# A change to a kernel

A Trainium2 kernel in raw Bass. Each change is traced through the code before it is run; then its result is given, and at the end why.

## The inputs

The reference program's inputs, by name, type and shape:

~~~text
x: float32 [8, 512, 512]
ctx_1024: float32 [8, 77, 512]
cond_1024: float32 [8, 512]
mask_BxS2_bf1: bool [8, 77]
mask_SxS_bk0: bool [512, 512]
L0_xcond_Wq: float32 [512, 512]
L0_xcond_bq: float32 [512]
L0_xcond_Wkv: float32 [512, 1024]
L0_xcond_bkv: float32 [1024]
L0_xcond_Wp: float32 [512, 512]
L0_xcond_bp: float32 [512]
L0_xcond_Wss_q: float32 [512, 1024]
L0_xcond_bss_q: float32 [1024]
L0_xcond_Wss_kv: float32 [512, 1024]
L0_xcond_bss_kv: float32 [1024]
L1_xcond_adaLN_W: float32 [512, 4608]
L1_xcond_adaLN_b: float32 [4608]
L1_xcond_norm1_w: float32 [512]
L1_xcond_qkv_W: float32 [512, 1536]
L1_xcond_attn_out_W: float32 [512, 512]
L1_xcond_normc_w: float32 [512]
L1_xcond_cq_W: float32 [512, 512]
L1_xcond_ck_W: float32 [512, 512]
L1_xcond_cv_W: float32 [512, 512]
L1_xcond_co_W: float32 [512, 512]
L1_xcond_norm2_w: float32 [512]
L1_xcond_mlp_W1: float32 [512, 2048]
L1_xcond_mlp_b1: float32 [2048]
L1_xcond_mlp_W2: float32 [2048, 512]
L1_xcond_mlp_b2: float32 [512]
~~~

## The kernel

This version passes the check below. Parts that the changes do not touch are left out, as marked.

~~~python
from contextlib import ExitStack
import numpy as np
import concourse.bass as bass
from concourse import mybir
F32 = mybir.dt.float32
F32R = mybir.dt.float32r
BF16 = mybir.dt.bfloat16
U8 = mybir.dt.uint8
ALU = mybir.AluOpType
ACT = mybir.ActivationFunctionType
AX_X = mybir.AxisListType.X
P = 128
B = 8
S = 512
D = 512
L = 77
NH = 16
HD = D // NH
KC = D // P
TT = S // P
HG = P // HD
NG = NH // HG
GL = HG * L
FF = 4 * D
NF = FF // P
EPS = 1e-5
SCALE = float(HD) ** -0.5
BIG = float(np.finfo(np.float32).max)
# ... lines 29 to 34 stand in the diff
        self.per, self.unit, self.base = per, unit, per if base is None else base
    @property
    def credit(self):
        return self.base * self.unit
    def at(self, b, k):
        return (b * self.per + (self.base + k)) * self.unit
PASSED = {}
def wait_apart(eng, sem, value):
    eng.wait_ge(sem, value)
    eng.sem_inc(PASSED[eng.engine], 1)
def one(ap3):
# ... lines 46 to 54 stand in the diff
    pass
def prologue(nc, k):
    with ExitStack() as ctx:
        def sb(name, shape, dt=F32):
            return ctx.enter_context(nc.sbuf_tensor("p_" + name, shape, dt))
        def ps(name):
            return ctx.enter_context(nc.psum_tensor("p_ps_" + name, [P, 512], F32))
        used = []
        def sem(name):
            used.append(ctx.enter_context(nc.semaphore("p_" + name)))
            return used[-1]
        cond = sb("cond", [B, 2, D])
        cond_t = sb("cond_t", [P, 2, KC, 32])
        bias_rows = sb("bias_rows", [P, 4, D])
        mod_rows = sb("mod_rows", [P, 4, D])
        mod_cols = sb("mod_cols", [P, 4, KC, P])
# ... lines 71 to 76 left out
        ctx_raw = sb("ctx_raw", [L, B, D])
        ctx_n = ring[4]
        ctx_nn = sb("ctx_nn", [L, B, D])
        ctx_t = sb("ctx_t", [P, 2, KC, B * L])
        stats = sb("stats", [L, B, 6])
# ... lines 82 to 87 left out
        keys = [sb(f"keys{n}", [P, 4 * L]) for n in range(2)]
        vals = [sb(f"vals{n}", [P, D]) for n in range(2)]
# ... lines 90 to 104 left out
        for w, bias, n, src in (("L0_xcond_Wss_q", "L0_xcond_bss_q", 2, 0), ("L0_xcond_Wss_kv", "L0_xcond_bss_kv", 2, 0),
                                ("L1_xcond_adaLN_W", "L1_xcond_adaLN_b", 9, 1)):
# ... lines 107 to 111 left out
        def _(sp):
            sp.dma_start(cond[:, 1, :], k.ins["cond_1024"]).then_inc(cond_in, 16)
            for n in range(8):
                w, _, c0, _ = blocks[n]
# ... lines 116 to 138 left out
            for layer in range(2):
                for m in range(KC):
                    for half in range(2):
                        sp.wait_ge(k_evac, n + 1)
                        sp.dma_start(k.keys[layer][4 * half:4 * half + 4, m].rearrange("b p t -> p b t"),
                                     keys[n % 2][:, :].rearrange("p (b t) -> p b t", b=4)).then_inc(k_out[n % 2], 16)
# ... lines 145 to 188 left out
        def _(dve):
# ... lines 190 to 233 left out
            for n in range(2 * len(vtiles)):
# ... lines 235 to 238 left out
                if n < len(vtiles):
                    dve.tensor_tensor(vals[n % 2][0:tn, :], acc[2 + n % 2][0:tn, :], bv_rows[0:tn, :], ALU.add).then_inc(v_evac, 1)
                else:
                    dve.tensor_copy(vals[n % 2][0:tn, :], acc[2 + n % 2][0:tn, :]).then_inc(v_evac, 1)
        @block.tensor
        def _(pe):
# ... lines 245 to 249 left out
            last.then_inc(cond_tp, 1)
            pe.wait_ge(cond_td, 1)
            for q in range(4):
# ... lines 253 to 255 left out
                for c in range(KC):
                    for n in mine:
                        r = 32 * (n % 4)
                        last = pe.matmul(acc[q][r:r + 32, :], cond_t[:, blocks[n][3], c, :], ring[n % 8][:, c, :],
                                         start=c == 0, stop=c == KC - 1)
                last.then_inc(rows_mm, 1)
            for q in range(4):
                n = P if q < 3 else 32
                pe.wait_ge(rows_done, q + 1)
                for c in range(KC):
                    last = pe.transpose(tp[q][:, c * P:c * P + n], mod_rows[0:n, q, c * P:(c + 1) * P], k.ident[0:n, 0:n])
                last.then_inc(cols_tp, 1)
            for n in range(16):
                src = ctx_raw if n < 8 else ctx_nn
                c, half = n % 8 // 2, n % 2
# ... lines 271 to 279 left out
                for j in range(4):
                    last = pe.transpose(tp[n % 4][:, j * L:(j + 1) * L], src[:, 4 * half + j, c * P:(c + 1) * P], k.ident[0:L, 0:L])
                last.then_inc(ctx_tp, 1)
# ... lines 283 to 285 left out
            for layer in range(2):
# ... lines 287 to 290 left out
                for i in range(8):
                    n, m, half = layer * 8 + i, i // 2, i % 2
                    if n >= 2:
                        pe.wait_ge(k_evac, n - 1)
                    for c in range(KC):
                        last = pe.matmul(acc[n % 2][:, 0:4 * L], wk[:, c, m * P:(m + 1) * P],
                                         ctx_t[:, 1 - layer, c, 4 * L * half:4 * L * half + 4 * L], start=c == 0, stop=c == KC - 1)
                    last.then_inc(k_mm, 1)
                for t, (t0, tn) in enumerate(vtiles):
                    n = layer * len(vtiles) + t
                    if n >= 2:
                        pe.wait_ge(v_evac, n - 1)
                    for c in range(KC):
                        w = wkv[:, c, D:2 * D] if layer == 0 else cv[:, c, :]
                        last = pe.matmul(acc[2 + n % 2][0:tn, :], ctx_t[:, 1 - layer, c, t0:t0 + tn], w, start=c == 0, stop=c == KC - 1)
                    last.then_inc(v_mm, 1)
        engines.close()
        with nc.Block() as tidy:
            @tidy.sync
            def _(sp):
                for s in used:
                    sp.sem_clear(s)
class Norm:
    def __init__(self, nc, ctx, tag):
        def count(name, per, unit=1):
            return Count(nc, ctx, f"{tag}_{name}", per, unit)
        self.x_in = count("x_in", 1, 16)
        self.stats_done = count("stats_done", TT)
        self.mean_var = count("mean_var", TT)
        self.var_eps_done = count("var_eps_done", 1)
        self.rstd_done = count("rstd_done", 1)
        self.normed = count("normed", TT)
# ... lines 323 to 333 stand in the diff
    wait_apart(pool, nm.mean_var.sem, nm.mean_var.at(n, TT))
    pool.tensor_scalar(bf["var_eps"][:, :], bf["mv"][:, :, 1], EPS, None, ALU.add).then_inc(nm.var_eps_done.sem, 1)
    pool.wait_ge(nm.var_eps_done.sem, nm.var_eps_done.at(n, 1))
    pool.tensor_tensor(bf["rstd"][:, :], bf["var_eps"][:, :], neg_half[:, :], ALU.pow).then_inc(nm.rstd_done.sem, 1)
def norm_apply(dve, nm, bf, n):
    dve.wait_ge(nm.rstd_done.sem, nm.rstd_done.at(n, 1))
    for t in range(TT):
        dve.tensor_scalar(bf["x"][:, t, :], bf["x"][:, t, :], bf["mv"][:, t, 0:1], bf["rstd"][:, t:t + 1],
                          ALU.subtract, ALU.mult).then_inc(nm.normed.sem, 1)
def norm_buffers(sb):
    return {"x": sb("x", [P, TT, D]), "stats": sb("stats", [P, TT, 6]), "mv": sb("mv", [P, TT, 2]),
            "rstd": sb("rstd", [P, TT]), "var_eps": sb("var_eps", [P, TT]), "mod": sb("mod", [P, 2, KC, 1])}
def mod_copy(dve, nm, bf, mod, b, n, used, used_at):
    dve.wait_ge(used.sem, used_at)
    dve.tensor_copy(bf["mod"][:, :, :, :], mod[:, :, :, bass.ds(b, 1)]).then_inc(nm.mod_done.sem, 1)
def split(dve, nm, n, c, full, high, low):
    dve.tensor_copy(high, full).then_inc(nm.high.sem, 1)
    dve.wait_ge(nm.high.sem, nm.high.at(n, c + 1))
    dve.tensor_tensor(low, full, high.bitcast(F32), ALU.subtract).then_inc(nm.low.sem, 1)
class Weights:
# ... lines 354 to 360 left out
        for n, (src, _, _, _) in enumerate(chunks):
# ... lines 362 to 364 left out
    def high(self, act, chunks):
        for n, (_, high, _, scale) in enumerate(chunks):
            act.wait_ge(self.chunk_in[n % 4], 16 * (n // 4 + 1))
            if scale != 1.0:
                act.mul(self.stage[:, n % 4, :], self.stage[:, n % 4, :], scale).then_inc(self.scaled, 1)
                act.wait_ge(self.scaled, 1 + sum(c[3] != 1.0 for c in chunks[:n]))
            act.copy(high, self.stage[:, n % 4, :]).then_inc(self.high_done, 1)
    def low(self, dve, chunks):
        for n, (_, high, low, _) in enumerate(chunks):
            dve.wait_ge(self.high_done, n + 1)
            dve.tensor_tensor(low, self.stage[:, n % 4, :], high.bitcast(F32), ALU.subtract).then_inc(self.low_done, 1)
def weight_chunks(w, cols, high, low, scale=1.0):
    return [(w[c * P:(c + 1) * P, cols], high[:, c, :], low[:, c, :], scale) for c in range(KC)]
class CrossCounts:
    def __init__(self, nc, ctx):
        def count(name, per, unit=1):
            return Count(nc, ctx, f"x_{name}", per, unit)
        self.norm = Norm(nc, ctx, "x")
        self.keys_in = count("keys_in", HG, 16)
        self.vals_in = count("vals_in", 1, 16)
        self.gate_in = count("gate_in", 1, 16)
        self.res_in = count("res_in", 1, 16)
        self.dense_mm = count("dense_mm", 8)
        self.dense_out = count("dense_out", 8)
        self.scored = count("scored", 16)
        self.masked = count("masked", 16)
        self.row_max = count("row_max", 16)
        self.shifted = count("shifted", 16)
        self.exped = count("exped", 16)
        self.summed = count("summed", 16)
        self.inverted = count("inverted", 16)
        self.probs = count("probs", 16)
        self.turned = count("turned", 16)
        self.turned_out = count("turned_out", 16)
        self.attended = count("attended", NG)
        self.att_high = count("att_high", NG)
        self.att_low = count("att_low", NG)
        self.projected = count("projected", TT)
        self.gated = count("gated", TT)
        self.added = count("added", TT)
        self.stored = Count(nc, ctx, "x_stored", 1, 16, base=0)
def cross_phase(nc, k, c, layer, src, dst):
    with ExitStack() as ctx:
        def sb(name, shape, dt=F32):
            return ctx.enter_context(nc.sbuf_tensor(f"x{layer}_" + name, shape, dt))
        def ps(name):
            return ctx.enter_context(nc.psum_tensor(f"x{layer}_ps_" + name, [P, 512], F32))
        off = layer * B
        nm = c.norm
        if layer == 0:
            wq, wo, mod, gate_op = "L0_xcond_Wq", "L0_xcond_Wp", k.mod[0], ALU.add
        else:
            wq, wo, mod, gate_op = "L1_xcond_cq_W", "L1_xcond_co_W", k.mod[2], ALU.mult
# ... lines 418 to 433 stand in the diff
        bq = sb("bq", [P, KC])
        mask = sb("mask", [P, L])
        if layer == 1:
            mask_u8, ctx_mask = sb("mask_u8", [P, B * L], U8), sb("ctx_mask", [P, B * L])
        dense, score_ps, turn_ps = [ps(f"dense{n}") for n in range(2)], [ps(f"score{n}") for n in range(2)], [ps(f"turn{n}") for n in range(2)]
        att_ps, out_ps = ps("att"), ps("out")
        wt = Weights(nc, ctx, f"x{layer}", res)
        bq_in, keys_zeroed, mask_done = (ctx.enter_context(nc.semaphore(f"x{layer}_{x}")) for x in ("bq_in", "keys_zeroed", "mask_done"))
        mask_in = bq_in
        chunks = weight_chunks(k.ins[wq], slice(0, D), wqh, wql) + weight_chunks(k.ins[wo], slice(0, D), woh, wol)
        def heads4(ap):
            return ap.rearrange("p (h t) -> p h t", h=HG)
# ... lines 446 to 479 stand in the diff
                sp.sem_inc(nm.x_in.sem, nm.x_in.credit)
                for q in (c.keys_in, c.vals_in, c.gate_in, c.res_in):
                    sp.sem_inc(q.sem, q.credit)
# ... lines 483 to 493 stand in the diff
                wait_apart(sp, c.attended.sem, c.attended.at(b + off, 0))
                sp.dma_start(vals[:, :], k.vals[layer][bass.ds(b * L, L), :]).then_inc(c.vals_in.sem, 16)
            def load_res(b, first=False):
                if layer == 1:
                    wait_apart(sp, c.gated.sem, c.gated.at(b + off, 0))
                    sp.dma_start(gate[:, :], k.gates[1][bass.ds(b, 1), :].rearrange("o n -> (o n)").partition_broadcast(P)).then_inc(c.gate_in.sem, 16)
                if not (layer == 0 and first):
                    wait_apart(sp, c.stored.sem, c.stored.at(b + off, 0))
                sp.dma_start(res[:, :, :], row(src, b)).then_inc(c.res_in.sem, 16)
            load_x(0)
            wt.load(sp, chunks)
            if layer == 0:
                sp.dma_start(bq[:, :], k.ins["L0_xcond_bq"].rearrange("(c p) -> p c", p=P), allow_slow_non_contiguous=True).then_inc(bq_in, 16)
# ... lines 507 to 595 stand in the diff
                dve.sem_inc(c.masked.sem, c.masked.credit)
            wt.low(dve, chunks)
            if layer == 1:
# ... lines 599 to 618 stand in the diff
                    raw = out
# ... lines 620 to 714 stand in the diff
    with ExitStack() as ctx:
        def sb(name, shape, dt=F32):
            return ctx.enter_context(nc.sbuf_tensor("s_" + name, shape, dt))
        def ps(name):
            return ctx.enter_context(nc.psum_tensor("s_ps_" + name, [P, 512], F32))
        def count(name, per, unit=1, base=None):
            return Count(nc, ctx, "s_" + name, per, unit, base)
        mod = k.mod[1]
        nm = Norm(nc, ctx, "s")
        gate_in, res_in = count("gate_in", 1, 16), count("res_in", 1, 16)
        stored = count("stored", 1, 16, base=0)
        dense_mm = count("dense_mm", 16)
        act_dense = count("act_dense", 8)
        cos_done, shuffled = count("cos_done", 8), count("shuffled", 8)
        sin_done, roped = count("sin_done", 8), count("roped", 8)
        qk_high, qk_low = count("qk_high", 8), count("qk_low", 8)
        stack_in = [count(f"stack_in{w}", 12 * NG, 16) for w in range(2)]
        scored, masked, exped, inverted, probs_done = (count(x, 2 * HS) for x in ("scored", "masked", "exped", "inverted", "probs_done"))
        turned, turned_out = count("turned", 2 * HS), count("turned_out", 2 * HS)
        attended, att_out = count("attended", 2 * NG), count("att_out", 2 * NG)
        projected, gated_done, added = count("projected", TT), count("gated_done", TT), count("added", TT)
        mask_in, mask_done, rope_in, wo_in = (ctx.enter_context(nc.semaphore("s_" + x)) for x in ("mask_in", "mask_done", "rope_in", "wo_in"))
        bf = norm_buffers(sb)
        res = bf["x"]
        wh, wl = sb("wh", [P, KC, 3 * D], F32R), sb("wl", [P, KC, 3 * D], F32R)
        wo = sb("wo", [P, KC, D])
        full = sb("full", [P, 2, S])
        xh, xl = sb("xh", [P, KC, S], F32R), sb("xl", [P, KC, S], F32R)
        rope = sb("rope", [P, 2, S // 2])
        with_cos, swapped = sb("with_cos", [P, 2, S]), sb("swapped", [P, 2, S])
        parts = sb("parts", [P, 2, 2, S], F32R)
        stacks = [sb(f"stack{w}", [3 * HD, 2 * HG, S], F32R) for w in range(2)]
        vals = [sb(f"vals{n}", [P, TT, D]) for n in range(2)]
        mask_add = sb("mask_add", [P, TT, S], BF16)
        scores = sb("scores", [P, 2, S])
        low_score, sums, inv = sb("low_score", [P, PR]), sb("sums", [P, PR]), sb("inv", [P, PR])
        probs = sb("probs", [P, PR, S])
        probs_t = sb("probs_t", [P, HG, KC, S // 2])
        att = sb("att", [P, NG, S])
        gate, gated = sb("gate", [P, D]), sb("gated", [P, 2, D])
        mask_u8 = gated[:, 0, :].bitcast(U8).rearrange("p (t n) -> p t n", t=TT)
        dense, score_ps, turn_ps = [ps(f"dense{n}") for n in range(2)], [ps(f"score{n}") for n in range(2)], [ps(f"turn{n}") for n in range(2)]
        att_ps, out_ps = ps("att"), ps("out")
# ... lines 758 to 761 left out
        def schedule(eng, lag, head, tail, norm_in, norm_out, qk, value, project):
            def entry(b, par, before, after):
# ... lines 764 to 797 left out
        def nothing(*_):
            pass
# ... lines 800 to 806 left out
            def load_x(b):
                sp.dma_start(bf["x"][:, :, :], row(src, b)).then_inc(nm.x_in.sem, 16)
            def load_res(b):
                wait_apart(sp, gated_done.sem, gated_done.at(b, 0))
                sp.dma_start(gate[:, :], k.gates[0][bass.ds(b, 1), :].rearrange("o n -> (o n)").partition_broadcast(P)).then_inc(gate_in.sem, 16)
                sp.dma_start(res[:, :, :], row(src, b)).then_inc(res_in.sem, 16)
# ... lines 813 to 868 left out
            def project(b, t):
                if t == 0:
                    pool.wait_ge(res_in.sem, res_in.at(b, 1))
                pool.wait_ge(gated_done.sem, gated_done.at(b, t + 1))
                pool.tensor_tensor(res[:, t, :], res[:, t, :], gated[:, t % 2, :], ALU.add).then_inc(added.sem, 1)
                if t == TT - 1:
                    pool.wait_ge(added.sem, added.at(b, TT))
                    pool.dma_start(row(dst, b), res[:, :, :]).then_inc(stored.sem, 16)
# ... lines 877 to 886 left out
                    act.wait_ge(dense_mm.sem, dense_mm.at(b, dense_slot("norm", ch) + 1))
                    act.wait_ge(nm.low.sem, nm.low.at(b, ch - 1))
                    act.activation(full[:, ch % 2, :], dense[ch % 2][:, :], ACT.Identity, bias=bf["mod"][:, 1, ch, :],
                                   scale=bf["mod"][:, 0, ch, :]).then_inc(act_dense.sem, 1)
# ... lines 891 to 963 left out
            def project(b, t):
                if t == 0:
                    dve.wait_ge(gate_in.sem, gate_in.at(b, 1))
                dve.wait_ge(projected.sem, projected.at(b, t + 1))
                dve.wait_ge(added.sem, added.at(b, t - 1))
                dve.tensor_tensor(gated[:, t % 2, :], out_ps[:, :], gate[:, :], ALU.mult).then_inc(gated_done.sem, 1)
# ... lines 970 to 1034 left out
            def project(b, t):
                pe.wait_ge(att_out.sem, att_out.at(b, 2 * NG))
                pe.wait_ge(gated_done.sem, gated_done.at(b, t))
                for ch in range(KC):
                    last = pe.matmul(out_ps[:, :], att[:, ch, t * P:(t + 1) * P], wo[:, ch, :], start=ch == 0, stop=ch == KC - 1)
                last.then_inc(projected.sem, 1)
            schedule(pe, LAG, head, tail, nothing, norm_out, qk, value, project)
def mlp_phase(nc, k, src, dst):
    with ExitStack() as ctx:
        def sb(name, shape, dt=F32):
            return ctx.enter_context(nc.sbuf_tensor("m_" + name, shape, dt))
        def ps(name):
            return ctx.enter_context(nc.psum_tensor("m_ps_" + name, [P, 512], F32))
        def count(name, per, unit=1, base=None):
            return Count(nc, ctx, "m_" + name, per, unit, base)
        mod, mlag, ring = k.mod[3], 3, 4
        nm = Norm(nc, ctx, "m")
        gate_in, res_in, stored = count("gate_in", 1, 16), count("res_in", 1, 16), count("stored", 1, 16, base=0)
        norm_t, full_done = count("norm_t", KC), count("full_done", KC)
        hidden, gelu_done, h_high, h_low, summed = (count(x, NF) for x in ("hidden", "gelu_done", "h_high", "h_low", "summed"))
        bias_done, gated_done, biased, added = count("bias_done", 1), count("gated_done", TT), count("biased", TT), count("added", TT)
        b_in = ctx.enter_context(nc.semaphore("m_b_in"))
        bf = norm_buffers(sb)
        w1h, w1l = sb("w1h", [P, KC, FF], F32R), sb("w1l", [P, KC, FF], F32R)
        w2h, w2l = sb("w2h", [P, NF, D], F32R), sb("w2l", [P, NF, D], F32R)
        full = sb("full", [P, KC, S])
        xh, xl = sb("xh", [P, KC, S], F32R), sb("xl", [P, KC, S], F32R)
        hid = sb("hid", [P, 2, S])
        hh, hl = sb("hh", [P, ring, S], F32R), sb("hl", [P, ring, S], F32R)
        gate, gate_bias, b2 = sb("gate", [P, D]), sb("gate_bias", [P, D]), sb("b2", [P, D])
        gated = sb("gated", [P, 2, D])
        res = sb("res", [P, TT, D])
        b1 = sb("b1", [P, NF])
        hid_ps, norm_ps, out_ps = [ps(f"hid{n}") for n in range(2)], [ps(f"norm{n}") for n in range(2)], [ps(f"out{n}") for n in range(TT)]
# ... lines 1069 to 1073 left out
        def schedule(eng, norm_in, norm_t_, norm_split, up, down, finish):
            def entry(b, after):
                for f in range(NF):
                    up(b, f)
                    if f >= mlag:
                        down(b, f - mlag)
                    if after and f == 6:
                        norm_in(b + 1)
                    if after and f == 10:
                        norm_t_(b + 1)
                if after:
                    norm_split(b + 1)
                for f in range(NF - mlag, NF):
                    down(b, f)
                finish(b)
            norm_in(0)
            norm_t_(0)
            norm_split(0)
            with eng.Fori(0, B - 1) as b:
                entry(b, True)
            entry(B - 1, False)
        def nothing(*_):
            pass
# ... lines 1097 to 1101 left out
            def load_x(b):
                wait_apart(sp, full_done.sem, full_done.at(b, 0))
                sp.dma_start(bf["x"][:, :, :], row(src, b)).then_inc(nm.x_in.sem, 16)
            def load_res(b, first=False):
                wait_apart(sp, gated_done.sem, gated_done.at(b, 0))
                sp.dma_start(gate[:, :], k.gates[2][bass.ds(b, 1), :].rearrange("o n -> (o n)").partition_broadcast(P)).then_inc(gate_in.sem, 16)
                if not first:
                    wait_apart(sp, stored.sem, stored.at(b, 0))
                sp.dma_start(res[:, :, :], row(src, b)).then_inc(res_in.sem, 16)
# ... lines 1111 to 1125 left out
            def finish(b):
                pool.wait_ge(res_in.sem, res_in.at(b, 1))
                for t in range(TT):
                    pool.wait_ge(biased.sem, biased.at(b, t + 1))
                    pool.tensor_tensor(res[:, t, :], res[:, t, :], gated[:, t % 2, :], ALU.add).then_inc(added.sem, 1)
                pool.wait_ge(added.sem, added.at(b, TT))
                pool.dma_start(row(dst, b), res[:, :, :]).then_inc(stored.sem, 16)
# ... lines 1133 to 1146 left out
                                   scale=bf["mod"][:, 0, ch, :]).then_inc(full_done.sem, 1)
# ... lines 1148 to 1173 left out
            def finish(b):
                dve.wait_ge(gate_in.sem, gate_in.at(b, 1))
                dve.tensor_tensor(gate_bias[:, :], gate[:, :], b2[:, :], ALU.mult).then_inc(bias_done.sem, 1)
                dve.wait_ge(bias_done.sem, bias_done.at(b, 1))
                dve.wait_ge(summed.sem, summed.at(b, NF))
                for t in range(TT):
                    dve.wait_ge(added.sem, added.at(b, t - 1))
                    dve.tensor_tensor(gated[:, t % 2, :], out_ps[t][:, :], gate[:, :], ALU.mult).then_inc(gated_done.sem, 1)
                    dve.wait_ge(gated_done.sem, gated_done.at(b, t + 1))
                    dve.tensor_tensor(gated[:, t % 2, :], gated[:, t % 2, :], gate_bias[:, :], ALU.add).then_inc(biased.sem, 1)
# ... lines 1184 to 1225 left out
        k.keys = nc.dram_tensor("ctx_keys", (2, B, NG, P, L), F32).ap()
        k.vals = nc.dram_tensor("ctx_vals", (2, B * L, D), F32).ap()
# ... lines 1228 to 1230 left out
        k.ident = ctx.enter_context(nc.sbuf_tensor("ident", [P, P], F32))
        k.neg_half = ctx.enter_context(nc.sbuf_tensor("neg_half", [P, TT], F32))
        k.mod = [ctx.enter_context(nc.sbuf_tensor(f"mod{n}", [P, 2, KC, B], F32)) for n in range(4)]
# ... lines 1234 to 1256 left out
~~~

## The check

Each version is built for the chip and then run in the instruction-level simulator with its race detector on. The run must end, and the outputs must be finite and agree with the reference within bounds. A version can fail by a data race, a semaphore race, a deadlock, NaN or inf, wrong values, a read of memory that it has not written, or a refusal by the build. The simulator fills memory that was never written with NaN and refuses most reads of bytes that still belong to an earlier tile.

## Change 1, to the kernel above

~~~diff
--- before.py
+++ after.py
@@ -29,6 +29,13 @@
 BIG16 = 3.3895313892515355e38
 LAG = 3
 PR = 8
+STEPS = NG * TT
+TURN_LAG = HG + 1
+ATTEND_LAG = TURN_LAG + HG
+PROJECT_AT = 6
+QUERY_AT = 8
+NORM_TURN = 3
+NORM_STAGES = NORM_TURN + KC // 2
 class Count:
     def __init__(self, nc, ctx, name, per, unit=1, base=None):
         self.sem = ctx.enter_context(nc.semaphore(name))
@@ -46,9 +53,11 @@
     return ap3.rearrange("o p d -> (o p) d")
 def row(x, b):
     return one(x[bass.ds(b, 1)]).rearrange("(t p) d -> p t d", p=P)
-def split_matmul(pe, out, lhs, rhs):
+def split_matmul(pe, out, lhs, rhs, part=0, parts=1):
     terms = [(a, c) for (ah, al), (ch, cl) in zip(lhs, rhs) for a, c in ((ah, ch), (ah, cl), (al, ch))]
-    for n, (a, c) in enumerate(terms):
+    size = len(terms) // parts
+    for n in range(part * size, part * size + size):
+        a, c = terms[n]
         last = pe.matmul(out, a, c, start=n == 0, stop=n == len(terms) - 1)
     return last
 class Kernel:
@@ -323,11 +332,13 @@
         self.mod_done = count("mod_done", 1)
         self.high = count("high", KC)
         self.low = count("low", KC)
-def norm_stats(dve, nm, bf, n):
+def norm_chunks(i):
+    return range(2 * (i - NORM_TURN), 2 * (i - NORM_TURN) + 2) if i >= NORM_TURN else ()
+def norm_stats(dve, nm, bf, n, tiles=range(TT)):
     dve.wait_ge(nm.x_in.sem, nm.x_in.at(n, 1))
-    for t in range(TT):
+    for t in tiles:
         dve.bn_stats(bf["stats"][:, t, :], bf["x"][:, t, :]).then_inc(nm.stats_done.sem, 1)
-    for t in range(TT):
+    for t in tiles:
         wait_apart(dve, nm.stats_done.sem, nm.stats_done.at(n, t + 1))
         dve.bn_aggr(bf["mv"][:, t, :], bf["stats"][:, t, :]).then_inc(nm.mean_var.sem, 1)
 def norm_rstd(pool, nm, bf, n, neg_half):
@@ -418,16 +429,16 @@
         bf = norm_buffers(sb)
         wqh, wql = sb("wqh", [P, KC, D], F32R), sb("wql", [P, KC, D], F32R)
         woh, wol = sb("woh", [P, KC, D], F32R), sb("wol", [P, KC, D], F32R)
-        full = sb("full", [P, 2, S])
+        full = sb("full", [P, KC, S])
         xh, xl = sb("xh", [P, KC, S], F32R), sb("xl", [P, KC, S], F32R)
-        queries = sb("queries", [P, NG, S])
-        keys = sb("keys", [P, NG, GL])
+        queries = [sb(f"queries{n}", [P, NG, S]) for n in range(2)]
+        keys = [sb(f"keys{n}", [P, NG, GL]) for n in range(2)]
         vals = sb("vals", [L, D])
-        scores = sb("scores", [P, 2, GL])
-        mx, sums, inv = sb("mx", [P, 2, HG]), sb("sums", [P, 4, HG]), sb("inv", [P, 4, HG])
-        probs = sb("probs", [P, 8, GL])
-        probs_t = sb("probs_t", [L, HG, S])
-        ah, al = sb("ah", [P, NG, S], F32R), sb("al", [P, NG, S], F32R)
+        scores = sb("scores", [P, 4, GL])
+        mx, sums, inv = sb("mx", [P, 2, HG]), sb("sums", [P, STEPS, HG]), sb("inv", [P, STEPS, HG])
+        probs = sb("probs", [P, STEPS, GL])
+        probs_t = [sb(f"probs_t{n}", [L, HG, S]) for n in range(2)]
+        ah, al = [sb(f"ah{n}", [P, NG, S], F32R) for n in range(2)], [sb(f"al{n}", [P, NG, S], F32R) for n in range(2)]
         gate = sb("gate", [P, D])
         gated = sb("gated", [P, 2, D])
         res = sb("res", [P, TT, D])
@@ -446,34 +457,45 @@
         def per_head(ap):
             return ap.unsqueeze(2).broadcast_to([P, HG, L])
         block = ctx.enter_context(nc.Block())
-        def run(norm, query, attend, finish):
-            def entry(b, before, after):
-                attend(b, 0, None)
-                if before:
-                    attend(b - 1, None, NG - 1)
-                if after:
-                    norm(b + 1)
-                if before:
-                    finish(b - 1)
-                for g in range(1, NG):
-                    attend(b, g, None)
-                    attend(b, None, g - 1)
-                    if after:
-                        query(b + 1, g - 1)
-                if after:
-                    query(b + 1, NG - 1)
-            return entry
-        def schedule(eng, norm, query, attend, finish):
-            entry = run(norm, query, attend, finish)
-            norm(0)
+        def schedule(eng, score, turn, query, attend, norm, project):
+            def entry(b, par, before, after):
+                for n in range(STEPS):
+                    score(b, n, par)
+                    if n >= TURN_LAG:
+                        turn(b, n - TURN_LAG)
+                    elif before:
+                        turn(b - 1, n - TURN_LAG + STEPS)
+                    if after and n >= QUERY_AT:
+                        query(b + 1, (n - QUERY_AT) // 2, (n - QUERY_AT) % 2, 1 - par)
+                    g, rest = divmod(n - ATTEND_LAG, HG)
+                    if rest == 0 and g >= 0:
+                        attend(b, g, par)
+                    elif rest == 0 and before:
+                        attend(b - 1, g + NG, 1 - par)
+                    if after and n < NORM_STAGES:
+                        norm(b + 1, n)
+                    if before and 0 <= n - PROJECT_AT < 2 * TT:
+                        project(b - 1, (n - PROJECT_AT) // 2, (n - PROJECT_AT) % 2, 1 - par)
+            for n in range(NORM_STAGES):
+                norm(0, n)
             for m in range(NG):
-                query(0, m)
-            entry(0, False, True)
-            with eng.Fori(1, B - 1) as b:
-                entry(b, True, True)
-            entry(B - 1, True, False)
-            attend(B - 1, None, NG - 1)
-            finish(B - 1)
+                query(0, m, 0, 0)
+                query(0, m, 1, 0)
+            entry(0, 0, False, True)
+            with eng.Fori(0, B // 2 - 1) as j:
+                entry(j * 2 + 1, 1, True, True)
+                entry(j * 2 + 2, 0, True, True)
+            entry(B - 1, 1, True, False)
+            for h in range(NH - TURN_LAG, NH):
+                turn(B - 1, h)
+                if h % HG == ATTEND_LAG % HG:
+                    attend(B - 1, h // HG - 1, 1)
+            attend(B - 1, NG - 1, 1)
+            for t in range(TT):
+                project(B - 1, t, 0, 1)
+                project(B - 1, t, 1, 1)
+        def nothing(*_):
+            pass
         @block.sync
         def _(sp):
             if layer == 0:
@@ -483,11 +505,11 @@
             def load_x(b):
                 wait_apart(sp, c.dense_out.sem, c.dense_out.at(b + off, KC - 8))
                 sp.dma_start(bf["x"][:, :, :], row(src, b)).then_inc(nm.x_in.sem, 16)
-            def load_keys(b):
-                wait_apart(sp, c.scored.sem, c.scored.at(b + off, 0))
+            def load_keys(b, par):
+                wait_apart(sp, c.scored.sem, c.scored.at(b + off, HG - STEPS))
                 for r in range(HG):
                     rows = slice(HD * r, HD * r + HD)
-                    sp.dma_start(keys[rows, :, r * L:(r + 1) * L],
+                    sp.dma_start(keys[par][rows, :, r * L:(r + 1) * L],
                                  k.keys[layer][bass.ds(b, 1)].rearrange("o g p t -> (o p) g t")[rows]
                                  ).then_inc(c.keys_in.sem, 16)
             def load_vals(b):
@@ -507,89 +529,99 @@
                 sp.dma_start(gate[:, :], k.ins["L0_xcond_bp"].partition_broadcast(P)).then_inc(c.gate_in.sem, 16)
             else:
                 sp.dma_start(mask_u8[:, :], k.ins["mask_BxS2_bf1"].rearrange("b s -> (b s)").partition_broadcast(P)).then_inc(mask_in, 16)
-            sp.wait_ge(keys_zeroed, 1)
-            load_keys(0)
+            sp.wait_ge(keys_zeroed, 2)
+            load_keys(0, 0)
             load_vals(0)
             load_x(1)
             sp.wait_ge(wt.low_done, len(chunks))
             load_res(0, first=True)
-            load_keys(1)
-            load_vals(1)
-            with sp.Fori(2, B) as b:
-                load_x(b)
-                load_res(b - 1)
-                load_keys(b)
-                load_vals(b)
+            load_keys(1, 1)
+            with sp.Fori(0, B // 2 - 1) as j:
+                for i in range(2):
+                    b = j * 2 + 1 + i
+                    load_x(b + 1)
+                    load_keys(b + 1, i)
+                    load_vals(b)
+                    load_res(b)
+            load_vals(B - 1)
             load_res(B - 1)
         @block.gpsimd
         def _(pool):
-            pool.memset(keys[:, :, :], 0.0).then_inc(keys_zeroed, 1)
+            for n in range(2):
+                pool.memset(keys[n][:, :, :], 0.0).then_inc(keys_zeroed, 1)
             if layer == 0:
                 for q in (nm.var_eps_done, nm.rstd_done, c.probs, c.added):
                     pool.sem_inc(q.sem, q.credit)
-            def norm(b):
-                norm_rstd(pool, nm, bf, b + off, k.neg_half)
-            def attend(b, g, gv):
-                if g is None:
+            def norm(b, i):
+                if i == 1:
+                    norm_rstd(pool, nm, bf, b + off, k.neg_half)
+            def normalise(b, n):
+                pool.wait_ge(c.inverted.sem, c.inverted.at(b + off, n + 1))
+                pool.tensor_tensor(heads4(probs[:, n, :]), heads4(probs[:, n, :]), per_head(inv[:, n, :]), ALU.mult).then_inc(c.probs.sem, 1)
+            def score(b, n, par):
+                if n:
+                    normalise(b, n - 1)
+                if n == STEPS - 1:
+                    normalise(b, n)
+            def project(b, t, half, par):
+                if half == 0:
                     return
-                for n in range(4 * g, 4 * g + 4):
-                    slot = probs[:, g % 2 * 4 + n % 4, :]
-                    pool.wait_ge(c.inverted.sem, c.inverted.at(b + off, n + 1))
-                    pool.tensor_tensor(heads4(slot), heads4(slot), per_head(inv[:, n % 4, :]), ALU.mult).then_inc(c.probs.sem, 1)
-            def finish(b):
-                pool.wait_ge(c.res_in.sem, c.res_in.at(b + off, 1))
-                for t in range(TT):
-                    pool.wait_ge(c.gated.sem, c.gated.at(b + off, t + 1))
-                    pool.tensor_tensor(res[:, t, :], res[:, t, :], gated[:, t % 2, :], ALU.add).then_inc(c.added.sem, 1)
-                pool.wait_ge(c.added.sem, c.added.at(b + off, TT))
-                pool.dma_start(row(dst, b), res[:, :, :]).then_inc(c.stored.sem, 16)
-            schedule(pool, norm, lambda b, m: None, attend, finish)
+                if t == 0:
+                    pool.wait_ge(c.res_in.sem, c.res_in.at(b + off, 1))
+                pool.wait_ge(c.gated.sem, c.gated.at(b + off, t + 1))
+                pool.tensor_tensor(res[:, t, :], res[:, t, :], gated[:, t % 2, :], ALU.add).then_inc(c.added.sem, 1)
+                if t == TT - 1:
+                    pool.wait_ge(c.added.sem, c.added.at(b + off, TT))
+                    pool.dma_start(row(dst, b), res[:, :, :]).then_inc(c.stored.sem, 16)
+            schedule(pool, score, nothing, nothing, nothing, norm, project)
             pool.wait_ge(c.stored.sem, c.stored.at(B - 1 + off, 1))
         @block.scalar
         def _(act):
             if layer == 0:
-                for q in (c.dense_out, c.exped, c.turned_out, c.att_high):
+                for q in (c.dense_out, nm.high, c.exped, c.turned_out, c.att_high):
                     act.sem_inc(q.sem, q.credit)
             wt.high(act, chunks)
             if layer == 0:
                 act.wait_ge(bq_in, 16)
-            def norm(b):
+            def norm(b, i):
                 n = b + off
-                act.wait_ge(nm.mod_done.sem, nm.mod_done.at(n, 1))
-                for ch in range(KC):
+                if i == NORM_TURN:
+                    act.wait_ge(nm.mod_done.sem, nm.mod_done.at(n, 1))
+                for ch in norm_chunks(i):
                     act.wait_ge(c.dense_mm.sem, c.dense_mm.at(n, ch + 1))
-                    act.wait_ge(nm.low.sem, nm.low.at(n, ch - 1))
-                    act.activation(full[:, ch % 2, :], dense[ch % 2][:, :], ACT.Identity, bias=bf["mod"][:, 1, ch, :],
+                    act.wait_ge(nm.low.sem, nm.low.at(n, ch + 1 - KC))
+                    act.activation(full[:, ch, :], dense[ch % 2][:, :], ACT.Identity, bias=bf["mod"][:, 1, ch, :],
                                    scale=bf["mod"][:, 0, ch, :]).then_inc(c.dense_out.sem, 1)
-            def query(b, m):
-                n = b + off
-                act.wait_ge(c.dense_mm.sem, c.dense_mm.at(n, 5 + m))
-                act.wait_ge(c.scored.sem, c.scored.at(n, 4 * m + 4 - 16))
+                    act.wait_ge(c.dense_out.sem, c.dense_out.at(n, ch + 1))
+                    act.copy(xh[:, ch, :], full[:, ch, :]).then_inc(nm.high.sem, 1)
+            def query(b, m, half, par):
+                if half == 0:
+                    return
+                act.wait_ge(c.dense_mm.sem, c.dense_mm.at(b + off, 5 + m))
                 if layer == 0:
-                    act.activation(queries[:, m, :], dense[m % 2][:, :], ACT.Identity, bias=bq[:, m:m + 1]).then_inc(c.dense_out.sem, 1)
+                    act.activation(queries[par][:, m, :], dense[m % 2][:, :], ACT.Identity, bias=bq[:, m:m + 1]).then_inc(c.dense_out.sem, 1)
                 else:
-                    act.copy(queries[:, m, :], dense[m % 2][:, :]).then_inc(c.dense_out.sem, 1)
-            def attend(b, g, gv):
+                    act.copy(queries[par][:, m, :], dense[m % 2][:, :]).then_inc(c.dense_out.sem, 1)
+            def score(b, n, par):
                 n0 = b + off
-                if g is not None:
-                    act.wait_ge(c.turned.sem, c.turned.at(n0, 4 * (g - 1)))
-                    for n in range(4 * g, 4 * g + 4):
-                        act.wait_ge(c.shifted.sem, c.shifted.at(n0, n + 1))
-                        act.activation(probs[:, g % 2 * 4 + n % 4, :], scores[:, n % 2, :], ACT.Exp, scale=SCALE).then_inc(c.exped.sem, 1)
-                else:
-                    act.wait_ge(c.attended.sem, c.attended.at(n0, gv))
-                    for r in range(HG):
-                        h = HG * gv + r
-                        act.wait_ge(c.turned.sem, c.turned.at(n0, h + 1))
-                        act.copy(probs_t[:, r, :], turn_ps[h % 2][0:L, :]).then_inc(c.turned_out.sem, 1)
-                    act.wait_ge(c.attended.sem, c.attended.at(n0, gv + 1))
-                    act.wait_ge(c.projected.sem, c.projected.at(n0, 0))
-                    act.copy(ah[:, gv, :], att_ps[:, :]).then_inc(c.att_high.sem, 1)
-            schedule(act, norm, query, attend, lambda b: None)
+                if n % HG == 0:
+                    act.wait_ge(c.turned.sem, c.turned.at(n0, n + HG - STEPS))
+                act.wait_ge(c.shifted.sem, c.shifted.at(n0, n + 1))
+                act.activation(probs[:, n, :], scores[:, n % 4, :], ACT.Exp, scale=SCALE).then_inc(c.exped.sem, 1)
+            def turn(b, h):
+                n0 = b + off
+                if h % HG == 0:
+                    act.wait_ge(c.attended.sem, c.attended.at(n0, h // HG - 1))
+                act.wait_ge(c.turned.sem, c.turned.at(n0, h + 1))
+                act.copy(probs_t[h // HG % 2][:, h % HG, :], turn_ps[h % 2][0:L, :]).then_inc(c.turned_out.sem, 1)
+            def attend(b, g, par):
+                act.wait_ge(c.attended.sem, c.attended.at(b + off, g + 1))
+                act.copy(ah[par][:, g, :], att_ps[:, :]).then_inc(c.att_high.sem, 1)
+            schedule(act, score, turn, query, attend, norm, nothing)
         @block.vector
         def _(dve):
             if layer == 0:
-                for q in (nm.stats_done, nm.mean_var, nm.normed, nm.mod_done, nm.high, nm.low, c.row_max, c.shifted, c.summed,
+                for q in (nm.stats_done, nm.mean_var, nm.normed, nm.mod_done, nm.low, c.row_max, c.shifted, c.summed,
                           c.inverted, c.att_low, c.gated):
                     dve.sem_inc(q.sem, q.credit)
             else:
@@ -599,20 +631,33 @@
                 dve.wait_ge(mask_in, 16)
                 dve.tensor_scalar(ctx_mask[:, :], mask_u8[:, :], BIG, -BIG, ALU.mult, ALU.add).then_inc(mask_done, 1)
                 dve.wait_ge(mask_done, 1)
-            def norm(b):
+            def norm(b, i):
                 n = b + off
-                norm_stats(dve, nm, bf, n)
-                mod_copy(dve, nm, bf, mod, b, n, c.dense_out, c.dense_out.at(n, KC - 8))
-                norm_apply(dve, nm, bf, n)
-                dve.wait_ge(c.dense_mm.sem, c.dense_mm.at(n, 0))
-                for ch in range(KC):
-                    dve.wait_ge(c.dense_out.sem, c.dense_out.at(n, ch + 1))
-                    split(dve, nm, n, ch, full[:, ch % 2, :], xh[:, ch, :], xl[:, ch, :])
-            def shift(b, n):
+                if i < 2:
+                    norm_stats(dve, nm, bf, n, (2 * i, 2 * i + 1))
+                if i == 1:
+                    mod_copy(dve, nm, bf, mod, b, n, c.dense_out, c.dense_out.at(n, KC - 8))
+                if i == 2:
+                    norm_apply(dve, nm, bf, n)
+                for ch in norm_chunks(i):
+                    dve.wait_ge(nm.high.sem, nm.high.at(n, ch + 1))
+                    dve.tensor_tensor(xl[:, ch, :], full[:, ch, :], xh[:, ch, :].bitcast(F32), ALU.subtract).then_inc(nm.low.sem, 1)
+            def invert(b, n):
                 n0 = b + off
-                raw, out = heads4(score_ps[n % 2][:, 0:GL]), heads4(scores[:, n % 2, :])
+                dve.wait_ge(c.exped.sem, c.exped.at(n0, n + 1))
+                dve.tensor_reduce(sums[:, n, :], heads4(probs[:, n, :]), AX_X, ALU.add).then_inc(c.summed.sem, 1)
+                dve.wait_ge(c.summed.sem, c.summed.at(n0, n + 1))
+                dve.wait_ge(c.probs.sem, c.probs.at(n0, n + 1 - STEPS))
+                dve.reciprocal(inv[:, n, :], sums[:, n, :]).then_inc(c.inverted.sem, 1)
+            def score(b, n, par):
+                n0 = b + off
+                if n == 0 and layer == 1:
+                    dve.wait_ge(c.masked.sem, c.masked.at(b, 0))
+                    dve.tensor_copy(mask[:, :], ctx_mask[:, bass.ds(b * L, L)]).then_inc(mask_done, 1)
+                    dve.wait_ge(mask_done, b + 2)
+                raw, out = heads4(score_ps[n % 2][:, 0:GL]), heads4(scores[:, n % 4, :])
                 dve.wait_ge(c.scored.sem, c.scored.at(n0, n + 1))
-                dve.wait_ge(c.exped.sem, c.exped.at(n0, n - 1))
+                dve.wait_ge(c.exped.sem, c.exped.at(n0, n - 3))
                 if layer == 1:
                     dve.tensor_tensor(out, raw, mask[:, :].unsqueeze(1).broadcast_to([P, HG, L]), ALU.add).then_inc(c.masked.sem, 1)
                     dve.wait_ge(c.masked.sem, c.masked.at(b, n + 1))
@@ -620,95 +665,88 @@
                 dve.tensor_reduce(mx[:, n % 2, :], raw, AX_X, ALU.max).then_inc(c.row_max.sem, 1)
                 dve.wait_ge(c.row_max.sem, c.row_max.at(n0, n + 1))
                 dve.tensor_tensor(out, raw, per_head(mx[:, n % 2, :]), ALU.subtract).then_inc(c.shifted.sem, 1)
-            def invert(b, n):
+                if n:
+                    invert(b, n - 1)
+                if n == STEPS - 1:
+                    invert(b, n)
+            def attend(b, g, par):
+                dve.wait_ge(c.att_high.sem, c.att_high.at(b + off, g + 1))
+                dve.tensor_tensor(al[par][:, g, :], att_ps[:, :], ah[par][:, g, :].bitcast(F32), ALU.subtract).then_inc(c.att_low.sem, 1)
+            def project(b, t, half, par):
                 n0 = b + off
-                dve.wait_ge(c.exped.sem, c.exped.at(n0, n + 1))
-                dve.tensor_reduce(sums[:, n % 4, :], heads4(probs[:, n // 4 % 2 * 4 + n % 4, :]), AX_X, ALU.add).then_inc(c.summed.sem, 1)
-                dve.wait_ge(c.summed.sem, c.summed.at(n0, n + 1))
-                dve.wait_ge(c.probs.sem, c.probs.at(n0, n - 3))
-                dve.reciprocal(inv[:, n % 4, :], sums[:, n % 4, :]).then_inc(c.inverted.sem, 1)
-            def attend(b, g, gv):
-                n0 = b + off
-                if g is not None:
-                    if g == 0 and layer == 1:
-                        dve.wait_ge(c.masked.sem, c.masked.at(b, 0))
-                        dve.tensor_copy(mask[:, :], ctx_mask[:, bass.ds(b * L, L)]).then_inc(mask_done, 1)
-                        dve.wait_ge(mask_done, b + 2)
-                    for n in range(4 * g, 4 * g + 4):
-                        shift(b, n)
-                        if n > 4 * g:
-                            invert(b, n - 1)
-                    invert(b, 4 * g + 3)
-                else:
-                    dve.wait_ge(c.att_high.sem, c.att_high.at(n0, gv + 1))
-                    dve.tensor_tensor(al[:, gv, :], att_ps[:, :], ah[:, gv, :].bitcast(F32), ALU.subtract).then_inc(c.att_low.sem, 1)
-            def finish(b):
-                n0 = b + off
-                if layer == 0:
-                    dve.wait_ge(c.gate_in.sem, c.gate_in.at(0, 1))
-                else:
-                    dve.wait_ge(c.gate_in.sem, c.gate_in.at(b + 1, 1))
-                for t in range(TT):
-                    dve.wait_ge(c.projected.sem, c.projected.at(n0, t + 1))
-                    dve.wait_ge(c.added.sem, c.added.at(n0, t - 1))
-                    dve.tensor_tensor(gated[:, t % 2, :], out_ps[:, :], gate[:, :], gate_op).then_inc(c.gated.sem, 1)
-            schedule(dve, norm, lambda b, m: None, attend, finish)
+                if half == 0:
+                    return
+                if t == 0:
+                    dve.wait_ge(c.gate_in.sem, c.gate_in.at(0, 1) if layer == 0 else c.gate_in.at(b + 1, 1))
+                dve.wait_ge(c.projected.sem, c.projected.at(n0, t + 1))
+                dve.wait_ge(c.added.sem, c.added.at(n0, t - 1))
+                dve.tensor_tensor(gated[:, t % 2, :], out_ps[:, :], gate[:, :], gate_op).then_inc(c.gated.sem, 1)
+            schedule(dve, score, nothing, nothing, attend, norm, project)
         @block.tensor
         def _(pe):
             if layer == 0:
                 for q in (c.dense_mm, c.scored, c.turned, c.attended, c.projected):
                     pe.sem_inc(q.sem, q.credit)
             pe.wait_ge(wt.low_done, len(chunks))
-            def norm(b):
+            def norm(b, i):
                 n = b + off
-                pe.wait_ge(nm.normed.sem, nm.normed.at(n, TT))
-                for ch in range(KC):
+                if i == NORM_TURN:
+                    pe.wait_ge(nm.normed.sem, nm.normed.at(n, TT))
+                for ch in norm_chunks(i):
                     pe.wait_ge(c.dense_out.sem, c.dense_out.at(n, ch - 1))
                     for t in range(TT):
                         last = pe.transpose(dense[ch % 2][:, t * P:(t + 1) * P], bf["x"][:, t, ch * P:(ch + 1) * P], k.ident[:, :])
                     last.then_inc(c.dense_mm.sem, 1)
-            def query(b, m):
+            def query(b, m, half, par):
                 n = b + off
-                pe.wait_ge(nm.low.sem, nm.low.at(n, KC))
-                pe.wait_ge(c.dense_out.sem, c.dense_out.at(n, 4 + m - 1))
-                split_matmul(pe, dense[m % 2][:, :], [(wqh[:, ch, m * P:(m + 1) * P], wql[:, ch, m * P:(m + 1) * P]) for ch in range(KC)],
-                             [(xh[:, ch, :], xl[:, ch, :]) for ch in range(KC)]).then_inc(c.dense_mm.sem, 1)
-            def attend(b, g, gv):
+                if m == 0 and half == 0:
+                    pe.wait_ge(nm.low.sem, nm.low.at(n, KC))
+                if half == 0:
+                    pe.wait_ge(c.dense_out.sem, c.dense_out.at(n, 4 + m - 1))
+                last = split_matmul(pe, dense[m % 2][:, :], [(wqh[:, ch, m * P:(m + 1) * P], wql[:, ch, m * P:(m + 1) * P]) for ch in range(KC)],
+                                    [(xh[:, ch, :], xl[:, ch, :]) for ch in range(KC)], half, 2)
+                if half:
+                    last.then_inc(c.dense_mm.sem, 1)
+            def score(b, n, par):
+                n0, g, t = b + off, n // HG, n % HG
+                if n == 0:
+                    pe.wait_ge(c.keys_in.sem, c.keys_in.at(n0, HG))
+                if t == 0:
+                    pe.wait_ge(c.dense_out.sem, c.dense_out.at(n0, 5 + g))
+                freed, fn = (c.shifted, n0) if layer == 0 else (c.masked, b)
+                pe.wait_ge(freed.sem, freed.at(fn, n - 1))
+                pe.matmul(score_ps[n % 2][:, 0:GL], queries[par][:, g, t * P:(t + 1) * P], keys[par][:, g, :],
+                          start=True, stop=True).then_inc(c.scored.sem, 1)
+            def turn(b, h):
+                n0, g, r = b + off, h // HG, h % HG
+                if r == 0:
+                    pe.wait_ge(c.probs.sem, c.probs.at(n0, 4 * g + 4))
+                pe.wait_ge(c.turned_out.sem, c.turned_out.at(n0, h - 1))
+                for t in range(TT):
+                    last = pe.transpose(turn_ps[h % 2][0:L, t * P:(t + 1) * P], probs[:, 4 * g + t, r * L:(r + 1) * L], k.ident[:, :])
+                last.then_inc(c.turned.sem, 1)
+            def attend(b, g, par):
                 n0 = b + off
-                if g is not None:
-                    pe.wait_ge(c.dense_out.sem, c.dense_out.at(n0, 5 + g))
-                    pe.wait_ge(c.keys_in.sem, c.keys_in.at(n0, HG))
-                    freed, fn = (c.shifted, n0) if layer == 0 else (c.masked, b)
-                    for n in range(4 * g, 4 * g + 4):
-                        pe.wait_ge(freed.sem, freed.at(fn, n - 1))
-                        t = n % 4
-                        pe.matmul(score_ps[n % 2][:, 0:GL], queries[:, g, t * P:(t + 1) * P], keys[:, g, :],
-                                  start=True, stop=True).then_inc(c.scored.sem, 1)
-                else:
-                    pe.wait_ge(c.probs.sem, c.probs.at(n0, 4 * gv + 4))
-                    for r in range(HG):
-                        h = HG * gv + r
-                        pe.wait_ge(c.turned_out.sem, c.turned_out.at(n0, h - 1))
-                        for t in range(TT):
-                            last = pe.transpose(turn_ps[h % 2][0:L, t * P:(t + 1) * P],
-                                                probs[:, gv % 2 * 4 + t, r * L:(r + 1) * L], k.ident[:, :])
-                        last.then_inc(c.turned.sem, 1)
-                    pe.wait_ge(c.turned_out.sem, c.turned_out.at(n0, HG * gv + HG))
+                if g == 0:
                     pe.wait_ge(c.vals_in.sem, c.vals_in.at(n0, 1))
-                    pe.wait_ge(c.att_low.sem, c.att_low.at(n0, gv))
-                    for r in range(HG):
-                        h = HG * gv + r
-                        last = pe.matmul(att_ps[HD * r:HD * r + HD, :], vals[:, h * HD:(h + 1) * HD], probs_t[:, r, :],
-                                         start=True, stop=True)
-                    last.then_inc(c.attended.sem, 1)
-            def finish(b):
+                pe.wait_ge(c.turned_out.sem, c.turned_out.at(n0, HG * g + HG))
+                pe.wait_ge(c.att_low.sem, c.att_low.at(n0, g))
+                for r in range(HG):
+                    h = HG * g + r
+                    last = pe.matmul(att_ps[HD * r:HD * r + HD, :], vals[:, h * HD:(h + 1) * HD], probs_t[g % 2][:, r, :],
+                                     start=True, stop=True)
+                last.then_inc(c.attended.sem, 1)
+            def project(b, t, half, par):
                 n0 = b + off
-                pe.wait_ge(c.att_low.sem, c.att_low.at(n0, NG))
-                for t in range(TT):
+                if t == 0 and half == 0:
+                    pe.wait_ge(c.att_low.sem, c.att_low.at(n0, NG))
+                if half == 0:
                     pe.wait_ge(c.gated.sem, c.gated.at(n0, t))
-                    split_matmul(pe, out_ps[:, :], [(ah[:, ch, t * P:(t + 1) * P], al[:, ch, t * P:(t + 1) * P]) for ch in range(KC)],
-                                 [(woh[:, ch, :], wol[:, ch, :]) for ch in range(KC)]).then_inc(c.projected.sem, 1)
-            schedule(pe, norm, query, attend, finish)
+                last = split_matmul(pe, out_ps[:, :], [(ah[par][:, ch, t * P:(t + 1) * P], al[par][:, ch, t * P:(t + 1) * P]) for ch in range(KC)],
+                                    [(woh[:, ch, :], wol[:, ch, :]) for ch in range(KC)], half, 2)
+                if half:
+                    last.then_inc(c.projected.sem, 1)
+            schedule(pe, score, turn, query, attend, norm, project)
 HS = NG * 2 * HG
 ROT = [(d + HD // 2) % HD for d in range(HD)]
 def self_phase(nc, k, src, dst):
~~~

### Trace

1. Hunks in order.
   - Constants: STEPS 16, TURN_LAG 5, ATTEND_LAG 9, PROJECT_AT 6, QUERY_AT 8, NORM_STAGES 5.
   - `split_matmul` gains `part`, `parts`. `norm_chunks` and the `tiles` argument of `norm_stats` appear.
   - Buffers: `full` gets 4 slots; `queries`, `keys`, `probs_t`, `ah`, `al` become pairs; `scores` gets 4 slots; `sums`, `inv`, `probs` get 16.
   - `schedule` becomes a 16-step pipeline whose loop does two batches.
   - SP: loads reordered, `keys[par]`. Pool: two memsets, `normalise`. ACT: now makes `xh` and credits `nm.high`. DVE: new `norm`, `score`, `invert`. PE: `score`, `turn`, `attend`, split `query` and `project`.

2. Space, bytes per partition. x and small norm buffers 8384; four weights 32768; `full` 8192; xh/xl 16384; queries 16384; keys 2·4928 = 9856; vals 2048; scores 4928; mx/sums/inv 544; probs 19712; probs_t 16384; ah/al 32768; gate, gated, res 14336; bq, masks about 3400; visible residents about 1040. The sum is about 187,100. The Trainium skill gives about 208 KiB usable (212,992), so some 25 KB remain. PSUM: dense 2, score 2, turn 2, att, out, which is 8 banks as before.

3. Loop coverage. `entry(0, 0…)`; j = 0..2 gives batches 1..6 with par 1, 0; `entry(7, 1…)`. In an entry, attend falls at n = 1 (`divmod(-8,4)` = (-2,0), batch b-1 group 2), n = 5 (group 3), n = 9 (own group 0), n = 13 (group 1). Turns at n = 0..4 are h = 11..15 of b-1; at n = 5..15, h = 0..10. The tail turns 11..15, with attend 2 after h = 13 (13 % 4 = 9 % 4) and attend 3 at the end. Each index occurs once.

4. Are keys safe? SP calls `load_keys(b + 1, i)` with b = 2j+1+i, so b+1 has parity i. It waits `c.scored.at(b + off, HG - STEPS)`: four scores of the preceding batch, hence all of the batch that last used this buffer. PE had also passed its `keys_in` wait by then, so the next increments cannot fill it. Both memsets precede through `sp.wait_ge(keys_zeroed, 2)`. At start, `load_keys(0, 0)` needs 4 against a credit of 16.

5. Does SP's order block? `load_x(b+1)` needs batch b's normalisation, issued in entry b-1, steps 3 and 4. `load_keys(b+1)` needs score 3 of b. `load_vals(b)` needs attend 3 of b-1, at step 5 of entry b; PE needs those vals at step 9. `load_res(b)` needs the store of b-1, issued at pool step 13 of entry b. The next `load_x` is first needed in entry b+1. No wait points forward to its own consumer. Before the loop `load_x(1)` precedes `load_res(0)` and `load_keys(1, 1)`, so entry 0's norm(1) is served.

6. Is the removal of `dve.wait_ge(c.dense_mm.sem, c.dense_mm.at(n, 0))` harmful to xh and xl? ACT writes `xh` after `dense_mm.at(n, ch + 1)`, signalled by a transpose that PE issues after all queries of the previous batch. The Trainium skill states that matmuls start and complete in program order, so those reads are over. DVE writes `xl` after `nm.high`, which follows. `full[:, ch]` is reused after `nm.low.at(n, ch + 1 - KC)`, the previous batch's same chunk. ACT's own read of `full` waits on `dense_out`. Credits: `nm.high` moved whole from DVE to ACT, which is also its only incrementer.

7. Queries lose the `scored` wait. `queries[1-par]` is written during entry b, steps 9..15, and was last read by scores of b-1. ACT waits for `dense_mm.at(b+1, 5+m)`, on a PE matmul behind those scores, so it is ordered. PE reads after `dense_out.at(n0, 5 + g)`.

8. ah/al lose the `projected` wait. `ah[par]` of batch b was read by project(b-2), steps 6..13 of entry b-1. ACT's copy waits on `attended` of batch b, a later PE instruction. `att_ps` is rewritten after `att_low.at(n0, g)`, behind ACT's and DVE's reads in turn.

9. probs. Slot n is rewritten after `turned.at(n0, n + HG - STEPS)`, n = 0, 4, 8, 12: values of 4, 8, 12, 16 turns of the previous batch, each the whole group stored there. `sums[n]` follows `exped`, thus turned, probs and inverted of the previous batch. `inv[n]` waits `probs.at(n0, n + 1 - STEPS)`. `probs_t[g % 2]` waits `attended.at(n0, g - 1)`, so group g-2 is done; g = 0 asks for three of the previous batch, which covers its group 2.

10. `scores` slot n % 4 waits `exped.at(n0, n - 3)`, so exp n-4 is done; n = 0 gives 13, covering index 12. But `mx` still has two slots while the wait relaxed from n-1 to n-3. Can reduce n overwrite before subtract n-2 has read it? At step n-1 DVE runs `invert(b, n - 2)`, which waits for exp n-2, itself behind shifted n-2. For n = 0 and 1, step 15 did `invert(b, 15)`. The slot is free. Score PSUM n waits shifted (layer 0) or masked (layer 1) n-1, the last PSUM reader in each.

11. Split accumulation: 12 terms, halves of 6, `start` at 0 and `stop` at 11. Between halves PE writes score, turn, att, and the other of dense/out, all other banks; norm's dense writes end at n = 4, queries start at 8. The skill says `first_mm` clears only its own bank, so partial sums survive. The signal sits on half 1 only.

12. Deadlock by step. Step 9: PE turn(4) needs probs 8, from pool normalise(7) at step 8, DVE invert(7) at step 8, ACT exp 7 at step 7. ACT query waits PE step 9 query half 1, issued before attend; DVE attend waits ACT attend after that. Norm: DVE stats at 0 and 1, pool rstd at 1, apply at 2, PE at 3. Both halves of stats wait the same x_in, and the next load needs later work. Step 7: project half 1, gated, pool add; res_in(b-1) was loaded after step 13 of the prior entry. Step 15: invert 14 and 15 need exp 15, which ACT issues first in its step. In the tail, ACT turn(12) needs two attends, already issued. All closes.

13. Layer 1: `masked` is credited there and indexed by b without off; the mask copy waits `masked.at(b, 0)`, and after it DVE waits `mask_done` b+2. The layer 0 gate waits 32 = credit 16 + one load; layer 1 asks 48 at b = 0. Consistent. Final negative waits stay within credits.

14. Weighing: no fault was found. The riskiest new access is the `mx` rewrite, closed by `dve.wait_ge(c.exped.sem, c.exped.at(n0, n + 1))` in `invert`; next, the `ah` rewrite, closed by `act.wait_ge(c.attended.sem, c.attended.at(b + off, g + 1))`. The remaining risk is in unseen lines and in ordering carried only through several engines. The forecast is a pass.

Verdict before the run: it passes the check (chance of passing: 85 in 100).

### Result

The version passed the check.

## Why change 1 passed

A near version deadlocked:

~~~text
DeadlockException: Deadlock detected!
simulate(): machine quiescent with 13 timeline(s) still parked — deadlock:
  Core 0: DVE waits for SP, SP waits for PE, PE waits for DVE.
  The program has branches, so an instruction said to be still to come may never run.
  Core 0: DVE is stuck at I-2200 (BNStats, kernel.py:340): x_x_in (Sem146) is 48 and must be >= 64. SP I-834 (DMACopy, kernel.py:507) would add 16, but comes 6 instructions after I-814, where SP is stuck; 5 more instructions would add to it.
[cut]
~~~

From that version to this one:

~~~diff
--- before.py
+++ after.py
@@ -540,8 +540,8 @@
                 for i in range(2):
                     b = j * 2 + 1 + i
+                    load_x(b + 1)
+                    load_keys(b + 1, i)
                     load_vals(b)
-                    load_x(b + 1)
                     load_res(b)
-                    load_keys(b + 1, i)
             load_vals(B - 1)
             load_res(B - 1)
~~~

The fragile point is SP's order inside its loop, now `load_x(b + 1)`, `load_keys(b + 1, i)`, `load_vals(b)`. `load_vals(b)` waits `c.attended.at(b + off, 0)`, which includes attend 3 of batch b-1. PE issues that attend only at step 5 of entry b. DVE, however, reaches `norm(b + 1, 0)` at step 0 of entry b and waits there for x of batch b+1.

The near version put `load_vals(b)` before `load_x(b + 1)`. Its message fits batch 2 in layer 0: `nm.x_in.at(2, 1)` = (2 + 1 + 1)·16 = 64, and 48 is the credit of 16 plus two loads. SP is likely parked in `load_vals(1)`, though the message names only I-814. PE then cannot get past score 2, because `freed.at(fn, n - 1)` needs DVE's step 1, so attend 3 of batch 0 is never issued. That is the reported cycle of DVE, SP and PE.

In this version `load_x(2)` waits only for the four normalised chunks of batch 1, made in entry 0. `load_keys(2, 0)` waits for four scores of batch 1, which PE can now issue because DVE goes on to step 1. The deciding rule comes from the code: each queue issues in order, so a load must not stand behind a wait that its own consumer must help to meet with work it issues after its wait for that load.

On a chip. No chip run of this version is shown, and a pass in the simulator leaves that open.

The trace in hindsight. The forecast was right. Step 5 decided it: it set each SP load against the step that frees it, and `load_x` and `load_vals` also against the step that needs them, with attend 3 of b-1 at step 5 correctly placed, and found no forward wait. It did not say that exchanging two of the loads would close a cycle.

Step 2 is false in "visible residents about 1040": `ident` 512, `neg_half` 16 and the four `mod` tensors 1024 give 1552, so its total becomes about 187,600 and about 25 KB still remain. The other recounted numbers hold, among them the attend steps 1, 5, 9 and 13 and the gate values 32 and 48.

The run settles the doubt left in step 14 about unseen lines, for the simulator only.

To carry over. When a loop is software-pipelined so that the next item's load is consumed early in the current entry, check that no earlier wait on the loading queue needs work that the consuming engines issue after that point.
